# A change to a kernel

A Trainium2 kernel in raw Bass. Each change is traced through the code before it is run; then its result is given, and at the end why.

## The inputs

The reference program's inputs, by name, type and shape:

~~~text
x: float32 [4, 512, 512]
fside_BxS2xS2_0: float32 [4, 512, 512]
ctx_1024: float32 [4, 512, 256]
L0_attn_w_qa: float32 [512, 384]
L0_attn_q_norm_w: float32 [384]
L0_attn_w_qb: float32 [384, 3072]
L0_attn_w_kva: float32 [512, 192]
L0_attn_kv_norm_w: float32 [128]
L0_attn_w_kvb: float32 [128, 4096]
L0_attn_w_o: float32 [2048, 512]
L0_ffn_router_w: float32 [8, 512]
L0_ffn_w1: float32 [8, 512, 128]
L0_ffn_w2: float32 [8, 128, 512]
L0_ffn_w3: float32 [8, 512, 128]
~~~

## The kernel

This version passes the check below. Parts that the changes do not touch are left out, as marked.

~~~python
import concourse.bass as bass
from concourse import mybir
from contextlib import ExitStack
import math
B, L, D = 4, 512, 512
P = 128
TB = L // P
NT = B * TB
DC = D // P
H, DN, DR, DV = 16, 128, 64, 128
QL, KVL = 384, 128
QC = QL // P
AW = QL + KVL + DR
NPAIR = B * H // 2
# ... lines 15 to 18 left out
ROUND = 12582912.0
QMAX = 127.0
def decoder_layer(nc, x, fside, ctxw, w_qa, q_norm_w, w_qb, w_kva, kv_norm_w, w_kvb, w_o,
# ... lines 22 to 26 left out
    def sem(name):
        return es.enter_context(nc.semaphore(name))
    def at(t, off, n):
        return t[:, off:off + n]
    x1_dram = nc.dram_tensor("x_after_attention", (B, L, D), fp32, kind="Internal").ap()
    with es:
        ident16 = es.enter_context(nc.sbuf_tensor("ident16", [P, P], fp16))
        identb = es.enter_context(nc.sbuf_tensor("identb", [P, P], bf16))
        identf = es.enter_context(nc.sbuf_tensor("identf", [P, P], fp32))
        maskb = es.enter_context(nc.sbuf_tensor("maskb", [P, P], bf16))
        scal = es.enter_context(nc.sbuf_tensor("scal", [P, 40], fp32))
        banks = [es.enter_context(nc.psum_tensor(f"bank{i}", [P, 512], fp32)) for i in range(8)]
# ... lines 39 to 53 left out
        arena = es.enter_context(nc.sbuf_tensor("arena", [P, ARENA], fp32))
        place = [0]
        def take(cols, dt=fp32):
            words = cols if dt in (fp32, u32) else (cols + 1) // 2
            a = arena[:, place[0]:place[0] + words]
            place[0] += words
            assert place[0] <= ARENA, place
            return a if dt == fp32 else a.bitcast(dt)
        WA = take(2 * DC * AW, fp16)
        WQ = take(2 * QC * H * DN, fp16)
        WR = take(2 * QC * H * DR, fp16)
# ... lines 65 to 77 left out
        XA = take(TB * D)
# ... lines 79 to 85 left out
        XT = take(D)
# ... lines 87 to 108 left out
        SB = take(QC * H * (DN + DR))
# ... lines 110 to 118 left out
        const_made = sem("const_made")
        tab_in = sem("tab_in")
        wa_in, wb_in, wk_in, wo_in, nw_in = (sem(n) for n in ("wa_in", "wb_in", "wk_in", "wo_in", "nw_in"))
        normed = sem("normed")
        amax_done, amax_all, units = sem("amax_done"), sem("amax_all"), sem("units")
        wa_hi, wa_lo = sem("wa_hi"), sem("wa_lo")
        hw_hi, hw_lo = sem("hw_hi"), sem("hw_lo")
        ho_hi, ho_lo, ho_own = sem("ho_hi"), sem("ho_lo"), sem("ho_own")
        hw_t, wr_hi, wr_lo = sem("hw_t"), sem("wr_hi"), sem("wr_lo")
        hw_q, hw_o = sem("hw_q"), sem("hw_o")
        hw_qh, hw_ql, hw_oh, hw_ol = sem("hw_qh"), sem("hw_ql"), sem("hw_oh"), sem("hw_ol")
        dve_set = sem("dve_set")
        xt_in, ln_stat, ln_agg, ln_var, ln_rstd, xn_made, xn_hi, xn_lo = (
            sem(n) for n in ("xt_in", "ln_stat", "ln_agg", "ln_var", "ln_rstd", "xn_made", "xn_hi", "xn_lo"))
        xn_t, xn_te, qa_mm, kv_mm, sq_done, sv_made, srq_made = (
            sem(n) for n in ("xn_t", "xn_te", "qa_mm", "kv_mm", "sq_done", "sv_made", "srq_made"))
        cf_made, ch_hi, ch_lo, kr_own, kr_made, cn_made, ct_t, kr_t, ct_te, kr_te = (
            sem(n) for n in ("cf_made", "ch_hi", "ch_lo", "kr_own", "kr_made", "cn_made", "ct_t", "kr_t", "ct_te", "kr_te"))
        srq_pow = sem("srq_pow")
        s_mm, s_max, s_bias, s_exp, s_rc, s_hi, s_lo = (
            sem(n) for n in ("s_mm", "s_max", "s_bias", "s_exp", "s_rc", "s_hi", "s_lo"))
        pt_in = [sem(f"pt_in{k}") for k in range(TB)]
        s_r4 = sem("s_r4")
        pv_mm, o_hi, o_lo, qn_mm, qn_hi, qn_lo = (sem(n) for n in ("pv_mm", "o_hi", "o_lo", "qn_mm", "qn_hi", "qn_lo"))
        r_mm, r_swap, r_rot, r_sin, r_sum, r_own, r_hi, r_split = (
            sem(n) for n in ("r_mm", "r_swap", "r_rot", "r_sin", "r_sum", "r_own", "r_hi", "r_split"))
        tab_t, tab_made = sem("tab_t"), sem("tab_made")
        y_mm, y_added, xa_in, xa_out = sem("y_mm"), sem("y_added"), sem("xa_in"), sem("xa_out")
# ... lines 147 to 154 left out
        def rows_of(par, first, n, rows, tile):
            v = at(arena16, place_of(par) + first, n).rearrange("p (a q) -> p a q", a=rows)
# ... lines 157 to 167 left out
        def kr(par, kind, tok, n):
            return at(arena16, place_of(par) + (CT_N + CN_N + kind * L + tok), n)
# ... lines 170 to 179 left out
        def qr(par, kind, tok, n):
            return QR[:, (par * 3 + kind) * L + tok:(par * 3 + kind) * L + tok + n]
        def pt(hp, hl, kt, q, n):
            o = ((hp * TB + kt) * 2 + hl) * L + q
            return PT[:, o:o + n]
        def pt_blocks(hp, k):
            return PT[:, hp * 4096:(hp + 1) * 4096].rearrange("p (t q) -> p t q", t=2 * TB)[
                :, 0:2 * (k + 1), k * P:(k + 1) * P]
        def pf(k):
            return PF[:, k * (k + 1) // 2 * P:(k + 1) * (k + 2) // 2 * P]
        def ph(k):
            return PH[:, k * (k + 1) * P:(k + 1) * (k + 2) * P]
        def ph_part(k, hl):
            return ph(k).rearrange("p (t l c) -> p t l c", l=2, c=P)[:, :, hl, :]
        def walk(pair):
            for i in range(NPAIR):
                n = i // 2 + TB
                pair(i, i & 1, first=(i == 0), last=(i == NPAIR - 1),
                     prep=(n, (n >> 2) & 1, n & 3) if n < NT else None,
                     ahead=n + 1 if i & 1 and n + 1 < NT else None)
        def started(q):
            return not (isinstance(q, int) and q < 0)
        XALL_AT = XA_AT - (B - 1) * TB * D
        XALL = arena[:, XALL_AT:XALL_AT + NT * D]
        place[0] = 0
        WF = [take(TB * D) for _ in range(2)]
        WC = [take(TB * INNER) for _ in range(2)]
        W1S = take(E * D)
        assert place[0] <= early_free
        W3S = take(E * D)
        W1B, W3B, W2B = (take(E * D, bf16) for _ in range(3))
        moe = place[0]
        NX = [take(TB * D) for _ in range(2)]
        HF = [take(TB * D) for _ in range(2)]
# ... lines 214 to 226 stand in the diff
        sm = [take(100) for _ in range(2)]
        AMT = [t[:, 0:32] for t in sm]
# ... lines 229 to 235 stand in the diff
        place[0] = moe
        MXT = take(D)
        XT32, XTB = take(D), take(D, bf16)
        MSG = take(E * FF)
        MH = take(E * FF, bf16)
        MHT = take(E * FF, bf16)
        ms = take(100)
        m6, mmv, mcar, meps, mrs = ms[:, 0:6], ms[:, 6:8], ms[:, 8:9], ms[:, 9:10], ms[:, 10:11]
        SCO, MX, IXF, IOTA, WV, WV2 = (ms[:, 16 + 8 * k:24 + 8 * k] for k in range(6))
        IX = ms[:, 64:72].bitcast(u32)
        DZ, EZ, DEN, P1, P2, mcar2 = (ms[:, 72 + k:73 + k] for k in range(6))
        (wf_in, wc_in, w1_in, w3_in, w2_in, rw_in, w_cast) = (
            sem(n) for n in ("wf_in", "wc_in", "w1_in", "w3_in", "w2_in", "rw_in", "w_cast"))
# ... lines 249 to 258 stand in the diff
        rt_t, rt_made = sem("rt_t"), sem("rt_made")
        m_stat, m_agg, m_var, m_rstd, m_norm, m_t, m_t32, m_tb = (
            sem(n) for n in ("m_stat", "m_agg", "m_var", "m_rstd", "m_norm", "m_t", "m_t32", "m_tb"))
        m_sc, m_own, m_dz, m_ez, m_w = (sem(n) for n in ("m_sc", "m_own", "m_dz", "m_ez", "m_w"))
        m_x, m_silu, m_h, m_ht, m_hte, m_y, m_out, y_out = (
            sem(n) for n in ("m_x", "m_silu", "m_h", "m_ht", "m_hte", "m_y", "m_out", "y_out"))
        LIN = ((D, 0), (INNER, 1))
        def batch_of(r, u):
            return (r * 2 + (u + B - 1)) & (B - 1)
        def layer_of(r, l, u):
            return r * 4 + (l * 2 + u)
        def xall(n):
            return at(XALL, n * D, D)
        def load_weights(sp, u, l, b, after=None):
            w, s, done = ((fside, WF, wf_in), (ctxw, WC, wc_in))[l]
            if after is not None:
                sp.wait_ge(w_q, after * TB + TB)
                sp.wait_ge(done, 32)
            sp.dma_start(s[u].rearrange("p (t n) -> p t n", t=TB),
                         w[b].rearrange("(t p) n -> p t n", p=P)).then_inc(done, 16)
        def first_weights(sp):
            sp.wait_ge(qn_mm, 2 * NPAIR)
            for l in range(2):
                for u in range(2):
                    load_weights(sp, u, l, batch_of(0, u))
        def later_sync(sp):
            for c in range(DC):
                sp.dma_start(W1S.rearrange("p (c e f) -> p c e f", c=DC, e=E)[:, c],
                             w1[:, c * P:(c + 1) * P, :].rearrange("e p f -> p e f")).then_inc(w1_in, 16)
            sp.wait_ge(y_added, NPAIR)
            for b in range(B - 1):
                sp.dma_start(at(XALL, b * TB * D, TB * D).rearrange("p (t n) -> p t n", t=TB),
                             x1_dram[b].rearrange("(t p) n -> p t n", p=P)).then_inc(x_in[b], 16)
            sp.dma_start(RWN[0:E, :], router_w).then_inc(rw_in, 16)
            for c in range(DC):
                sp.dma_start(W3S.rearrange("p (c e f) -> p c e f", c=DC, e=E)[:, c],
                             w3[:, c * P:(c + 1) * P, :].rearrange("e p f -> p e f")).then_inc(w3_in, 16)
            sp.wait_ge(w_cast, 1)
            sp.dma_start(W1S.rearrange("p (e n) -> p e n", e=E), w2.rearrange("e p n -> p e n")).then_inc(w2_in, 16)
            for l in range(2):
                for u in range(2):
                    load_weights(sp, u, l, batch_of(1, u), layer_of(0, l, u))
            for n in range(0, NT):
                sp.wait_ge(m_out, n + 1)
                sp.dma_start(out.rearrange("b l n -> (b l) n")[n * P:(n + 1) * P, :], xall(n)).then_inc(y_out, 16)
# ... lines 304 to 310 stand in the diff
                pool.tensor_tensor(SS[u][:, 0:c], AM[u][:, 0:c], phalf[:, 0:c], ALU.pow).then_inc(c_pow, 1)
            def scaled(r, l, u):
                wid = LIN[l][0]
                W = WF[u] if l == 0 else WC[u]
                pool.wait_ge(s_row, layer_of(r, l, u) + 1)
                for t in range(TB):
                    last = pool.tensor_tensor(HF[u][:, t * D:t * D + wid], W[:, t * wid:(t + 1) * wid],
                                              WSB[u][:, 0:wid], ALU.mult)
                last.then_inc(w_scaled, 1)
            for r in range(0, B // 2):
                for u in range(2):
                    pool.wait_ge(q_var, r * 2 + u + 1)
                    pool.tensor_tensor(qrs, qeps, half, ALU.pow).then_inc(q_rstd, 1)
                    root(r, 0, u)
                for u in range(2):
                    scaled(r, 0, u)
                for u in range(2):
                    for t in range(TB):
                        pool.wait_ge(act_s, (r * 2 + u) * TB + t + 1)
                        pool.tensor_tensor(AG[u][:, t * INNER:(t + 1) * INNER],
                                           SG[u][:, t * INNER:(t + 1) * INNER],
                                           HF[u][:, t * D + INNER:(t + 1) * D], ALU.mult).then_inc(act_m, 1)
                    root(r, 1, u)
                for u in range(2):
                    scaled(r, 1, u)
                pool.wait_ge(l_out, layer_of(r, 1, 0) * TB + TB)
                pool.tensor_tensor(pcar, half[:, 0:1], half[:, 0:1], ALU.mult)
                X = at(XALL, batch_of(r, 0) * TB * D, TB * D)
                pool.tensor_tensor(X, X, HF[0], ALU.add).then_inc(x2_made, 1)
            pool.wait_ge(l_out, B * 2 * TB)
            for e in range(E):
                last = pool.memset(IOTA[:, e:e + 1], float(e))
            last.then_inc(late_const, 1)
            def rstd_of(n):
                pool.wait_ge(m_var, n + 1)
                pool.tensor_tensor(mrs, meps, half[:, 0:1], ALU.pow).then_inc(m_rstd, 1)
            def second(n):
                pool.wait_ge(m_dz, n + 1)
                pool.tensor_tensor(EZ, eone, DZ, ALU.pow).then_inc(m_ez, 1)
            rstd_of(0)
            second(0)
            rstd_of(1)
            rstd_of(2)
            second(1)
            for n in range(1, NT - 2):
                rstd_of(n + 2)
                second(n + 1)
            second(NT - 1)
        def later_act(act):
            act.preload_act_table_set("silu_and_others")
            act.wait_ge(y_added, NPAIR)
            act.wait_ge(w1_in, DC * 16)
            act.activation(W1B, W1S, ACT.Copy).then_inc(w_cast, 1)
            act.wait_ge(w3_in, DC * 16)
            act.activation(W3B, W3S, ACT.Copy).then_inc(w_cast, 1)
            def rounded(r, l, u, kind):
                wid, li = LIN[l][0], layer_of(r, l, u)
# ... lines 368 to 373 stand in the diff
                    act.wait_ge(made, li * TB + t + 1)
                    act.activation(QX[u][:, t * D:t * D + wid], rows[:, t * stride:t * stride + wid], ACT.Copy,
                                   bias=-ROUND).then_inc(done, 1)
            def transposed(r, l, u, kind):
                wid, li = LIN[l][0], layer_of(r, l, u)
                c = wid // P
                tr, te, dst = ((x_t, x_te, QXT), (w_t, w_te, QWT))[kind]
                for t in range(TB):
                    act.wait_ge(tr, li * TB + t + 1)
                    act.activation(dst[u].rearrange("p (c q) -> p c q", c=DC)[:, 0:c, t * P:(t + 1) * P],
                                   bankb[4 * u + t % 2][:, 0:wid].rearrange("p (c q) -> p c q", c=c),
                                   ACT.Copy).then_inc(te, 1)
            def output_scales(r, l, u):
                act.wait_ge(w_row, layer_of(r, l, u) + 1)
                act.activation(WSB[u], banks[4 * u + 2][:, :], ACT.Copy).then_inc(wsb_made, 1)
            def silu(r, u):
                for t in range(TB):
                    act.wait_ge(l_out, layer_of(r, 0, u) * TB + t + 1)
                    act.activation(SG[u][:, t * INNER:(t + 1) * INNER], HF[u][:, t * D:t * D + INNER], ACT.Silu)\
                        .then_inc(act_s, 1)
            for r in range(0, B // 2):
                for l in range(2):
                    for u in range(2):
                        wid, li = LIN[l][0], layer_of(r, l, u)
                        act.wait_ge(v_bc, li * 2 + 2)
                        act.activation(WSB[u][:, 0:wid], banks[4 * u + 3][:, 0:wid], ACT.Copy).then_inc(s_row, 1)
                    rounded(r, l, 0, 0)
                    rounded(r, l, 1, 0)
                    transposed(r, l, 0, 0)
                    rounded(r, l, 0, 1)
                    transposed(r, l, 1, 0)
                    transposed(r, l, 0, 1)
# ... lines 406 to 414 left out
            act.activation(W2B, W1S, ACT.Copy).then_inc(w_cast, 1)
            def front(n):
                act.wait_ge(m_t, n + 1)
                act.activation(XTB, banks[0][:, :], ACT.Copy).then_inc(m_tb, 1)
                act.activation(XT32, banks[0][:, :], ACT.Copy).then_inc(m_t32, 1)
# ... lines 420 to 424 left out
            def evac(n):
                act.wait_ge(m_ht, n + 1)
                act.activation(MHT, bankb[6], ACT.Copy).then_inc(m_hte, 1)
# ... lines 428 to 434 left out
            evac(NT - 2)
            silus(NT - 1)
            evac(NT - 1)
        def later_dve(dve):
            def chain(sem_, turn, per):
                k = [0]
                def link(ins):
                    k[0] += 1
                    assert k[0] <= per
                    ins.then_inc(sem_, 1)
                    dve.wait_ge(sem_, turn * per + k[0])
                return link
            def norm_batch(r, u):
                s = r * 2 + u
                X = at(XALL, batch_of(r, u) * TB * D, TB * D)
                for t in range(TB):
                    last = dve.bn_stats(q6[:, 6 * t:6 * t + 6], xall(batch_of(r, u) * TB + t))
                last.then_inc(q_stat, 1)
                dve.wait_ge(q_stat, s + 1)
                dve.memset(qcar, 0.0)
                for t in range(TB):
                    last = dve.bn_aggr(qmv[:, 2 * t:2 * t + 2], q6[:, 6 * t:6 * t + 6])
                last.then_inc(q_agg, 1)
                dve.wait_ge(q_agg, s + 1)
                dve.tensor_scalar(qeps, qmv.rearrange("p (t a) -> p t a", a=2)[:, :, 1], 1e-5, None, ALU.add)\
                    .then_inc(q_var, 1)
                dve.wait_ge(q_rstd, s + 1)
                for t in range(TB):
                    dve.tensor_scalar(NX[u][:, t * D:(t + 1) * D], xall(batch_of(r, u) * TB + t),
                                      qmv[:, 2 * t:2 * t + 1], qrs[:, t:t + 1], ALU.subtract, ALU.mult)\
                        .then_inc(q_norm, 1)
# ... lines 466 to 472 stand in the diff
                    dve.wait_ge(c_t, li * 2 * TB + t + 1)
                    dve.tensor_reduce(AMT[u][:, a:a + c], banks[4 * u + t % 4][:, 0:wid].rearrange("p (c q) -> p c q", c=c),
                                      AX.X, ALU.max, apply_absolute_value=True).then_inc(c_bc, 1)
                dve.wait_ge(c_bc, li * 2 * TB + 2 * TB)
                for k in range(2):
                    last = dve.tensor_reduce(am[:, 4 * k:4 * k + c],
                                             AMT[u][:, 16 * k:16 * k + 16].rearrange("p (t c) -> p c t", c=4)[:, 0:c],
                                             AX.X, ALU.max)
                link(last)
                link(dve.tensor_scalar(am, am, 1e-6, None, ALU.max))
                link(dve.reciprocal(am[:, 4:4 + c], am[:, 4:4 + c]))
# ... lines 484 to 503 stand in the diff
                        last = dve.tensor_tensor(d3[:, t, 0:wid], m3[:, t, :], banks[4 * u + 2][:, 0:wid], ALU.mult)
                    vlink(last)
                else:
# ... lines 507 to 521 stand in the diff
                q = QX[u].rearrange("p (t n) -> p t n", t=TB)[:, :, 0:wid]
                dve.wait_ge(rounded, li * TB + TB)
                dve.tensor_scalar(q, q, QMAX, -QMAX, ALU.min, ALU.max).then_inc(done, 1)
            def outputs(r, l, u):
                li = layer_of(r, l, u)
                dve.wait_ge(wsb_made, li + 1)
                dve.wait_ge(qw_r, li * TB + TB)
                for t in range(TB):
                    dve.wait_ge(l_mm, li * TB + t + 1)
                    dve.scalar_tensor_tensor(out=HF[u][:, t * D:(t + 1) * D], in0=banks[4 * u + t % 2][:, :],
                                             scalar=XM[u][:, t:t + 1], in1=WSB[u], op0=ALU.mult,
                                             op1=ALU.mult).then_inc(l_out, 1)
                if l == 1 and u == 1:
# ... lines 535 to 541 stand in the diff
                        for b in range(B - 1):
                            dve.wait_ge(x_in[b], 16)
                    norm_batch(r, u)
                    scales(r, 0, u)
                for l in range(2):
                    quantise(r, l, 0, 0)
                    quantise(r, l, 1, 0)
                    clip(r, l, 0, 0)
                    quantise(r, l, 0, 1)
                    clip(r, l, 1, 0)
                    clip(r, l, 0, 1)
                    quantise(r, l, 1, 1)
                    outputs(r, l, 0)
                    clip(r, l, 1, 1)
                    if l == 0:
                        scales(r, 1, 0)
                    outputs(r, l, 1)
                    if l == 0:
                        scales(r, 1, 1)
            dve.wait_ge(x2_made, B)
            def stats(n):
                dve.bn_stats(m6, xall(n)).then_inc(m_stat, 1)
                dve.wait_ge(m_stat, n + 1)
                dve.memset(mcar, 0.0)
                dve.bn_aggr(mmv, m6).then_inc(m_agg, 1)
                dve.wait_ge(m_agg, n + 1)
                dve.tensor_scalar(meps, mmv[:, 1:2], 1e-5, None, ALU.add).then_inc(m_var, 1)
            def apply(n):
                dve.wait_ge(m_rstd, n + 1)
                if not (n == 0):
                    dve.wait_ge(m_t, n)
                dve.tensor_scalar(MXT, xall(n), mmv[:, 0:1], mrs, ALU.subtract, ALU.mult).then_inc(m_norm, 1)
            def norm(n):
                stats(n)
                apply(n)
            def route(n):
                link = chain(m_own, n, 7)
                dve.wait_ge(m_sc, n + 1)
                link(dve.tensor_copy(SCO, banks[1][:, 0:E]))
                dve.memset(mcar2, 0.0)
                link(dve.max(MX, SCO))
                dve.tensor_tensor(DZ, MX[:, 1:2], MX[:, 0:1], ALU.subtract).then_inc(m_dz, 1)
                link(dve.max_index(IX, MX, SCO))
                link(dve.tensor_copy(IXF, IX))
                dve.wait_ge(m_ez, n + 1)
                link(dve.tensor_scalar(DEN, EZ, 1.0, None, ALU.add))
                link(dve.reciprocal(P1, DEN))
                link(dve.tensor_tensor(P2, P1, EZ, ALU.mult))
                dve.tensor_scalar(WV, IOTA, IXF[:, 0:1], P1, ALU.is_equal, ALU.mult)
                dve.tensor_scalar(WV2, IOTA, IXF[:, 1:2], P2, ALU.is_equal, ALU.mult).then_inc(m_w, 1)
                dve.wait_ge(m_w, 2 * n + 1)
                dve.tensor_tensor(WV, WV, WV2, ALU.add).then_inc(m_w, 1)
            def gate(n):
                dve.wait_ge(m_silu, n + 1)
                dve.wait_ge(m_x, 2 * n + 2)
                dve.wait_ge(m_w, 2 * n + 2)
                if not (n == 0):
                    dve.wait_ge(m_ht, n)
                for e in range(E):
                    o = (e % 4) * FF
                    last = dve.scalar_tensor_tensor(out=MH[:, e * FF:(e + 1) * FF],
                                                    in0=banks[4 + e // 4][:, o:o + FF], scalar=WV[:, e:e + 1],
                                                    in1=MSG[:, e * FF:(e + 1) * FF], op0=ALU.mult, op1=ALU.mult)
                last.then_inc(m_h, 1)
# ... lines 606 to 612 stand in the diff
            route(0)
            norm(1)
            gate(0)
            norm(2)
            route(1)
            for n in range(1, NT - 2):
                gate(n)
                stats(n + 2)
                add_out(n - 1)
                apply(n + 2)
                route(n + 1)
            gate(NT - 2)
            add_out(NT - 3)
            route(NT - 1)
            gate(NT - 1)
            add_out(NT - 2)
            add_out(NT - 1)
        def later_pe(pe):
            def channels(r, l, u):
                wid, li = LIN[l][0], layer_of(r, l, u)
                W, src = (WF[u], NX[u]) if l == 0 else (WC[u], AG[u])
                pe.wait_ge(wf_in if l == 0 else wc_in, 32 * r + 32)
                if l == 1:
                    pe.wait_ge(l_out, (li - 1) * TB)
                for t in range(2 * TB):
                    if t >= TB:
                        pe.wait_ge(q_norm if l == 0 else act_m, (r * 2 + u) * TB + t - TB + 1)
                    if t >= 4:
                        pe.wait_ge(c_bc, li * 2 * TB + t - 3)
                    for q in range(wid // P):
                        a = (W if t < TB else src)[:, (t % TB) * wid + q * P:(t % TB) * wid + (q + 1) * P]
                        last = pe.transpose(banks[4 * u + t % 4][:, q * P:(q + 1) * P], a, identf[:, :])
# ... lines 645 to 654 stand in the diff
                for t in range(TB):
                    if t == 0:
                        pe.wait_ge(clipped, li + 1)
                    if t >= 2:
                        pe.wait_ge(te, li * TB + t - 1)
                    elif kind == 1:
                        pe.wait_ge(x_te, li * TB + TB)
                    for q in range(wid // P):
                        last = pe.transpose(bankb[4 * u + t % 2][:, q * P:(q + 1) * P],
                                            QX[u][:, t * D + q * P:t * D + (q + 1) * P], identb[:, :])
# ... lines 665 to 672 stand in the diff
                        pe.wait_ge(l_out, li * TB + t - 1)
                    for q in range(c):
# ... lines 675 to 681 stand in the diff
                for l in range(2):
                    for u in range(2):
                        spread(r, l, u)
                    for u in range(2):
                        quantised_t(r, l, u, 0)
                    quantised_t(r, l, 0, 1)
                    layer(r, l, 0)
                    quantised_t(r, l, 1, 1)
                    if l == 0:
                        channels(r, 1, 0)
                    layer(r, l, 1)
                    if l == 0:
                        channels(r, 1, 1)
            pe.wait_ge(rw_in, 16)
            pe.wait_ge(x2_made, B)
            for q in range(DC):
                last = pe.transpose(banks[7][:, q * E:(q + 1) * E], RWN[0:E, q * P:(q + 1) * P], identf[0:E, 0:E])
            last.then_inc(rt_t, 1)
            pe.wait_ge(rt_made, 1)
            pe.wait_ge(w_cast, 3)
            def front(n):
                pe.wait_ge(m_norm, n + 1)
                if not (n == 0):
                    pe.wait_ge(m_t32, n)
                for q in range(DC):
                    last = pe.transpose(banks[0][:, q * P:(q + 1) * P], MXT[:, q * P:(q + 1) * P], identf[:, :])
                last.then_inc(m_t, 1)
            def router(n):
                pe.wait_ge(m_t32, n + 1)
                if not (n == 0):
                    pe.wait_ge(m_own, 7 * n - 6)
                for q in range(DC):
# ... lines 714 to 758 left out
        def _(sp):
            def load_xa(b):
                src = x[b] if isinstance(b, int) else x[bass.ds(b, 1)].rearrange("a l n -> (a l) n")
                sp.dma_start(XA.rearrange("p (t n) -> p t n", t=TB),
                             src.rearrange("(t p) n -> p t n", p=P)).then_inc(xa_in, 16)
# ... lines 764 to 778 left out
            def load_xt(n):
# ... lines 780 to 782 left out
                src = xf[n * P:(n + 1) * P, :] if isinstance(n, int) else xf[n * P:(n + 1) * P, :]
                sp.dma_start(XT, src).then_inc(xt_in, 16)
            def store_xa(b):
                sp.wait_ge(y_added, 8 * b + 8)
                dst = x1_dram[b] if isinstance(b, int) else x1_dram[bass.ds(b, 1)].rearrange("a l n -> (a l) n")
                sp.dma_start(dst.rearrange("(t p) n -> p t n", p=P),
# ... lines 789 to 799 left out
            for i in range(NPAIR):
                for g in range(8):
# ... lines 802 to 809 left out
                    if i == NPAIR - 1 and g == 3:
# ... lines 811 to 813 left out
        def _(pool):
# ... lines 815 to 817 left out
            for t, fill in ((ident16, 1.0), (identb, 1.0), (identf, 1.0)):
# ... lines 819 to 822 left out
            for t in (ident16, identb, identf):
# ... lines 824 to 833 left out
            def bias(G, g):
# ... lines 835 to 840 left out
            def rope_sum(i):
                pool.wait_ge(r_rot, i + 1)
                pool.wait_ge(r_sin, i + 1)
                pool.tensor_tensor(RT1, RT1, RSW, ALU.add).then_inc(r_sum, 1)
# ... lines 845 to 847 left out
            def pair(i, j, first=False, last=False, prep=None, ahead=None):
                G = 8 * i
                for g in range(8):
                    bias(G + g, g)
# ... lines 852 to 907 left out
        def _(act):
            act.preload_act_table_set("exp_and_others")
            def split_rope(k):
                src = SB.rearrange("p (c h n) -> p c h n", c=QC, h=H)[:, :, 8 * k:8 * k + 8, DN:DN + DR]
                dst = WR[:, 0:QC * H * DR].rearrange("p (c h n) -> p c h n", c=QC, h=H)[:, :, 8 * k:8 * k + 8, :]
                for c in range(QC):
                    last = act.activation(dst[:, c], src[:, c], ACT.Copy, scale=ainv[:, 3:4])
                last.then_inc(wr_hi, 1)
            def split_head(h, hp):
# ... lines 917 to 919 left out
                act.activation(HBT[:, hp * 768:hp * 768 + 384], banks[0][:, 0:384], ACT.Copy, scale=ainv[:, 3:4])
                for kv in range(2):
                    last = act.activation(HKT[:, hp * 512 + kv * 256:hp * 512 + kv * 256 + P],
                                          banks[1][:, kv * P:(kv + 1) * P], ACT.Copy, scale=ainv[:, 1 + kv:2 + kv])
                last.then_inc(hw_hi, 1)
            def split_out(h, hp):
                if not (h < 2):
                    act.wait_ge(hw_o, h - 1)
                act.activation(HO[:, hp * 1024:hp * 1024 + D], at(SO, h * D, D), ACT.Copy,
                               scale=ainv[:, 4:5]).then_inc(ho_hi, 1)
            def head_products(h, hp):
                act.wait_ge(hw_q, h + 1)
                q3 = WQ[:, 0:QC * H * DN].rearrange("p (c n) -> p c n", c=QC)
                act.activation(q3[:, :, h * DN:(h + 1) * DN], banks[2][:, 0:384].rearrange("p (c n) -> p c n", c=QC),
                               ACT.Copy).then_inc(hw_qh, 1)
                act.wait_ge(hw_o, h + 1)
                act.activation(wo(0, h), banks[3][:, :], ACT.Copy).then_inc(hw_oh, 1)
            def prep_hi(n):
# ... lines 938 to 940 left out
                act.activation(XH[:, 0:D], XN, ACT.Copy).then_inc(xn_hi, 1)
            def prep_te(n, bank=P_BANK):
                act.wait_ge(xn_t, n + 1)
                act.activation(XNT, bank16[bank][:, :], ACT.Copy).then_inc(xn_te, 1)
# ... lines 945 to 950 left out
            def prep_scale(n):
# ... lines 952 to 954 left out
                act.activation(CF[:, 0:QL], banks[P_BANK][:, 0:QL], ACT.Copy, scale=srq[:, 0:1])
                act.activation(CF[:, QL:QL + KVL], banks[Y_BANK][:, 0:KVL], ACT.Copy,
                               scale=srq[:, 1:2]).then_inc(cf_made, 1)
            def prep_cn(n, par, tile):
                act.wait_ge(ch_lo, n + 1)
                act.activation(part_cn(par, tile), CH.rearrange("p (l c) -> p l c", l=2)[:, :, QL:QL + KVL],
                               ACT.Copy).then_inc(cn_made, 1)
            def exps(G, g):
# ... lines 963 to 967 left out
                act.activation(pf(k), banks[S_BANKS[G % 3]][:, 0:n], ACT.Exp, bias=NB[:, k:k + 1], scale=sc_exp,
                               accum_out=SUM[:, k:k + 1]).then_inc(s_exp, 1)
            def out_hi(Hd):
                gpar, slot = (Hd >> 3) & 1, Hd & 7
                act.wait_ge(pv_mm, Hd + 1)
                act.activation(ot(gpar, 0, slot, 0, L), banks[O_BANK][:, :], ACT.Copy).then_inc(o_hi, 1)
            def qn_hi_(Hd, h):
                act.wait_ge(qn_mm, Hd + 1)
                act.activation(qn(h, 0, 0, L), banks[Q_BANK][:, :], ACT.Copy).then_inc(qn_hi, 1)
            def rope_swap(i):
# ... lines 978 to 980 left out
                for a in range(0, P, 64):
                    for o in (0, 32):
                        last = act.activation(RSW[a + o:a + o + 32, :], banks[R_BANK][a + 32 - o:a + 64 - o, :], ACT.Copy)
                last.then_inc(r_swap, 1)
            def rope_hi(i, par):
# ... lines 986 to 988 left out
                act.activation(RHI, RT1, ACT.Copy).then_inc(r_own, 1)
                for h in range(2):
                    o = (par * 3 + h) * L
                    for a in range(0, P, DR):
                        last = act.activation(QR[a:a + DR, o:o + L], RT1[h * DR:(h + 1) * DR, :], ACT.Copy)
                last.then_inc(r_hi, 1)
            def pair(i, j, first=False, last=False, prep=None, ahead=None):
                G = 8 * i
# ... lines 997 to 1041 left out
            def norm_weights(c):
# ... lines 1043 to 1045 left out
                act.activation(w, w, ACT.Copy, scale=qnw[:, c:c + 1]).then_inc(normed, 1)
            prep_hi(0)
            act.wait_ge(units, 1)
            act.activation(WA[:, 0:DC * AW], SA, ACT.Copy, scale=ainv[:, 0:1]).then_inc(wa_hi, 1)
# ... lines 1050 to 1053 left out
            act.activation(COST, banks[0][:, :], ACT.Copy).then_inc(tab_made, 1)
            act.activation(SINT, banks[1][:, :], ACT.Copy).then_inc(tab_made, 1)
# ... lines 1056 to 1097 left out
            out_hi(2 * NPAIR - 1)
            later_act(act)
        @block.vector
        def _(dve):
# ... lines 1102 to 1106 left out
            def units_of_latents():
                dve.wait_ge(amax_all, 1)
                own(dve.tensor_scalar(amx[:, 0:3], amx[:, 0:3], 1e-30, None, ALU.max))
                own(dve.reciprocal(ainv[:, 0:3], amx[:, 0:3]))
                own(dve.tensor_tensor(uk, amx[:, 0:1], amx[:, 1:2], ALU.max))
                own(dve.reciprocal(ainv[:, 1:2], uk))
# ... lines 1113 to 1120 left out
            def units_of_heads():
                dve.wait_ge(amax_all, 2)
                own(dve.tensor_scalar(amx[:, 3:5], amx[:, 3:5], 1e-30, None, ALU.max))
                own(dve.reciprocal(ainv[:, 3:5], amx[:, 3:5]))
                own(dve.tensor_scalar(sc_exp, uk, amx[:, 3:4], 1.0 / math.sqrt(DN + DR), ALU.mult, ALU.mult))
                dve.tensor_scalar(sc_y, amx[:, 2:3], amx[:, 4:5], 1.0 / PSCALE, ALU.mult, ALU.mult).then_inc(units, 1)
            def split_rope(k):
                dve.wait_ge(wr_hi, k + 1)
                src = SB.rearrange("p (c h n) -> p c h n", c=QC, h=H)[:, :, 8 * k:8 * k + 8, DN:DN + DR]
                hi, lo = (WR[:, l * QC * H * DR:(l + 1) * QC * H * DR].rearrange("p (c h n) -> p c h n", c=QC, h=H)
                          [:, :, 8 * k:8 * k + 8, :] for l in range(2))
                for c in range(QC):
                    last = dve.scalar_tensor_tensor(out=lo[:, c], in0=src[:, c], scalar=ainv[:, 3:4], in1=hi[:, c],
# ... lines 1134 to 1154 left out
            def prep_ln(n):
                if n < TB:
                    dve.wait_ge(xa_in, 16)
                    src = XA[:, n * D:(n + 1) * D]
                else:
                    dve.wait_ge(xt_in, 16 * (n - TB) + 16)
                    src = XT
                dve.bn_stats(st6, src).then_inc(ln_stat, 1)
# ... lines 1163 to 1166 left out
                dve.tensor_scalar(veps, mv[:, 1:2], 1e-5, None, ALU.add).then_inc(ln_var, 1)
            def prep_xn(n):
                dve.wait_ge(ln_rstd, n + 1)
                src = XA[:, n * D:(n + 1) * D] if n < TB else XT
                dve.tensor_scalar(XN, src, mv[:, 0:1], rstd, ALU.subtract, ALU.mult).then_inc(xn_made, 1)
# ... lines 1172 to 1174 left out
            def prep_var(n):
                dve.wait_ge(sq_done, n + 1)
                dve.tensor_scalar(sv[:, 0:1], ssq[:, 0:1], ua2[:, 0:1], 1e-6, ALU.mult, ALU.add)
                dve.tensor_scalar(sv[:, 1:2], ssq[:, 1:2], ua2[:, 1:2], 1e-6, ALU.mult, ALU.add).then_inc(sv_made, 1)
# ... lines 1179 to 1192 left out
            def prep_rope_sum(n):
                dve.wait_ge(kr_own, 4 * n + 1)
                dve.tensor_tensor(KF[:, 0:DR], KF[:, 0:DR], KF[:, DR:2 * DR], ALU.add).then_inc(kr_own, 1)
# ... lines 1196 to 1223 left out
            def row_scale(G, g):
                k = g & 3
                dve.wait_ge(s_exp, G + 1)
                dve.reciprocal(RC[:, k:k + 1], SUM[:, k:k + 1]).then_inc(s_rc, 1)
# ... lines 1228 to 1256 left out
            def add_y(q):
# ... lines 1258 to 1260 left out
                dve.scalar_tensor_tensor(out=xa, in0=banks[Y_BANK][:, :], scalar=sc_y, in1=xa, op0=ALU.mult,
                                         op1=ALU.add).then_inc(y_added, 1)
            def pair(i, j, first=False, last=False, prep=None, ahead=None):
                G = 8 * i
# ... lines 1265 to 1368 left out
            def largest(dst, src):
                return dve.tensor_reduce(dst, src, AX.X, ALU.max, apply_absolute_value=True)
# ... lines 1371 to 1444 left out
            row_scale(8 * NPAIR - 1, 7)
            probs_hi(NPAIR - 1, 7)
            probs_lo(8 * NPAIR - 1, 7)
            out_lo(2 * NPAIR - 2)
            out_lo(2 * NPAIR - 1)
            for q in range(NPAIR - 5, NPAIR):
# ... lines 1451 to 1453 left out
        def _(pe):
            pe.wait_ge(const_made, 12)
            def transpose_head(h):
# ... lines 1457 to 1461 left out
                for c in range(QC):
                    o = c * H * (DN + DR) + h * (DN + DR)
                    pe.transpose(banks[0][:, c * P:(c + 1) * P], SB[:, o:o + DN], identf[:, :])
                for kv in range(2):
                    last = pe.transpose(banks[1][:, kv * P:(kv + 1) * P], at(SK, h * 256 + kv * P, P), identf[:, :])
# ... lines 1467 to 1489 left out
            def prep_mm(n):
                pe.wait_ge(xn_te, n + 1)
                for lo, wid, bank, done in ((0, QL, P_BANK, qa_mm), (QL, KVL + DR, Y_BANK, kv_mm)):
                    k = 0
                    for c in range(DC):
                        for a, b in TRI:
                            w = (b * DC + c) * AW + lo
                            last = pe.matmul(banks[bank][:, 0:wid], XNT[:, (a * DC + c) * P:(a * DC + c + 1) * P],
                                             WA[:, w:w + wid], start=(k == 0), stop=(k == 3 * DC - 1))
# ... lines 1499 to 1526 left out
            def rope_tables():
                pe.wait_ge(tab_in, 32)
                for n in range(2 * TB):
                    last = pe.transpose(banks[n // TB][:, n % TB * P:(n % TB + 1) * P], ROPEF[:, n * P:(n + 1) * P],
                                        identf[:, :])
# ... lines 1532 to 1573 left out
            def project(q, heads, prep=None):
                gp = (q >> 2) & 1
                if heads[0] == 0:
                    pe.wait_ge(o_lo, 8 * (q >> 2) + 8)
                    if not (q == 0):
                        pe.wait_ge(y_added, q)
# ... lines 1580 to 1587 left out
            def pair(i, j, first=False, last=False, prep=None, ahead=None):
                for g in range(8):
# ... lines 1590 to 1597 left out
                    if (j, g) == (0, 2):
                        if prep is not None:
                            if started(i - 5):
                                pe.wait_ge(y_added, i - 4)
# ... lines 1602 to 1681 left out
            values(NPAIR - 1, 1)
            project(NPAIR - 5, range(5, GH))
            for q in range(NPAIR - 4, NPAIR):
                project(q, range(GH))
            later_pe(pe)
def rope_table():
# ... lines 1688 to 1694 left out
    scale = 0.1 * math.log(factor) + 1.0
    c, s = np.cos(ang) * scale, np.sin(ang) * scale
# ... lines 1697 to 1702 left out
def kernel(**inputs):
# ... lines 1704 to 1709 left out
    for name in _INS + ['rope_table']:
        a = rope_table() if name == 'rope_table' else _np.ascontiguousarray(inputs[name])
        arrays[f"in_{name}"] = a
        args.append(nc.dram_tensor(f"in_{name}", a.shape, _mybir.dt.from_np(a.dtype), kind="ExternalInput").ap())
    args.append(nc.dram_tensor("out_0", (B, L, D), _mybir.dt.float32, kind="ExternalOutput").ap())
# ... lines 1715 to 1717 left out
~~~

## The check

Each version is built for the chip and then run in the instruction-level simulator with its race detector on. The run must end, and the outputs must be finite and agree with the reference within bounds. A version can fail by a data race, a semaphore race, a deadlock, NaN or inf, wrong values, a read of memory that it has not written, or a refusal by the build. The simulator fills memory that was never written with NaN and refuses most reads of bytes that still belong to an earlier tile.

## Change 1, to the kernel above

~~~diff
--- before.py
+++ after.py
@@ -214,13 +214,11 @@
         WSB = [take(D) for _ in range(1)]
         assert place[0] <= XALL_AT
         place[0] = XALL_AT + NT * D
-        ones = take(P)
         SG = [take(TB * INNER) for _ in range(2)]
         AG = [take(TB * INNER) for _ in range(2)]
         QX = [take(TB * D, bf16) for _ in range(2)]
         QXT = [take(DC * L, bf16) for _ in range(2)]
         QWT = [take(DC * L, bf16) for _ in range(2)]
-        DIAG = [take(2 * D) for _ in range(2)]
         WSB.append(take(D))
         RWN = take(D)
         RT = take(DC * E)
@@ -229,7 +227,7 @@
         AM = [t[:, 32:40] for t in sm]
         SS, RS = [t[:, 40:44] for t in sm], [t[:, 44:48] for t in sm]
         XM, WM = [t[:, 48:52] for t in sm], [t[:, 52:56] for t in sm]
-        IV = [t[:, 56:60] for t in sm]
+        IV = [(t[:, 56:60], t[:, 86:90]) for t in sm]
         q6, qmv, qcar = sm[0][:, 60:84], sm[1][:, 60:68], sm[1][:, 68:69]
         pcar = sm[0][:, 84:85]
         qeps, qrs = sm[1][:, 70:74], sm[1][:, 74:78]
@@ -249,10 +247,9 @@
         x_in = [sem(f"x_in{b}") for b in range(B - 1)]
         late_const = sem("late_const")
         q_stat, q_agg, q_var, q_rstd, q_norm = (sem(n) for n in ("q_stat", "q_agg", "q_var", "q_rstd", "q_norm"))
-        c_t, c_max, c_own, c_pow, c_diag, c_bc = (sem(n) for n in ("c_t", "c_max", "c_own", "c_pow", "c_diag", "c_bc"))
+        c_t, c_max, c_own, c_pow, c_inv, c_bc = (sem(n) for n in ("c_t", "c_max", "c_own", "c_pow", "c_inv", "c_bc"))
         x_q, x_t, x_te, w_q, w_t, w_te = (sem(n) for n in ("x_q", "x_t", "x_te", "w_q", "w_t", "w_te"))
-        qx_r, qw_r, v_diag, v_bc, v_own, l_mm, l_out = (
-            sem(n) for n in ("qx_r", "qw_r", "v_diag", "v_bc", "v_own", "l_mm", "l_out"))
+        qx_r, qw_r, v_bc, l_mm, l_out = (sem(n) for n in ("qx_r", "qw_r", "v_bc", "l_mm", "l_out"))
         w_row, s_row, w_scaled, qx_c, qw_c, x_own, w_own = (
             sem(n) for n in ("w_row", "s_row", "w_scaled", "qx_c", "qw_c", "x_own", "w_own"))
         act_s, act_m, wsb_made, x2_made = sem("act_s"), sem("act_m"), sem("wsb_made"), sem("x2_made")
@@ -304,7 +301,6 @@
             sp.wait_ge(y_out, 16 * NT)
         def later_pool(pool):
             pool.wait_ge(y_added, NPAIR)
-            pool.memset(ones, 1.0).then_inc(late_const, 1)
             def root(r, l, u):
                 c = LIN[l][0] // P
                 pool.wait_ge(c_max, layer_of(r, l, u) + 1)
@@ -368,6 +364,14 @@
                 made, done = ((x_q, qx_r), (w_q, qw_r))[kind]
                 stride = wid if kind == 0 else D
                 rows = (NX[u] if l == 0 else AG[u]) if kind == 0 else HF[u]
+                iv = IV[u][kind]
+                if kind == 0:
+                    act.wait_ge(x_own, li * 4 + 4)
+                else:
+                    act.wait_ge(w_own, li * 3 + 3)
+                for t in range(TB):
+                    w = rows[:, t * stride:t * stride + wid]
+                    act.activation(w, w, ACT.Copy, bias=ROUND, scale=iv[:, t:t + 1]).then_inc(made, 1)
                 if kind == 1:
                     act.wait_ge(x_t, li * TB + TB)
                 for t in range(TB):
@@ -466,7 +470,7 @@
             def scales(r, l, u):
                 wid, li = LIN[l][0], layer_of(r, l, u)
                 c = wid // P
-                link = chain(c_own, li, 5)
+                link = chain(c_own, li, 4)
                 am = AM[u]
                 for t in range(2 * TB):
                     a = (TB + t if t < TB else t - TB) * 4
@@ -484,20 +488,16 @@
                 dve.tensor_tensor(am[:, 0:c], am[:, 0:c], am[:, 4:4 + c], ALU.mult).then_inc(c_max, 1)
                 dve.wait_ge(c_pow, li + 1)
                 link(dve.tensor_scalar(SS[u][:, 0:c], SS[u][:, 0:c], 1e-6, None, ALU.max))
-                link(dve.reciprocal(RS[u][:, 0:c], SS[u][:, 0:c]))
-                for k, v in ((0, RS[u]), (1, SS[u])):
-                    for q in range(c):
-                        last = dve.tensor_scalar(DIAG[u][:, k * D + q * P:k * D + (q + 1) * P], identf[:, :],
-                                                 v[:, q:q + 1], None, ALU.mult)
-                last.then_inc(c_diag, 1)
+                dve.reciprocal(RS[u][:, 0:c], SS[u][:, 0:c]).then_inc(c_inv, 1)
             def quantise(r, l, u, kind):
                 wid, li = LIN[l][0], layer_of(r, l, u)
-                vlink = chain(*((x_own, w_own)[kind], li, (4, 3)[kind]))
+                own_ = (x_own, w_own)[kind]
+                vlink = chain(own_, li, (4, 3)[kind])
                 src = (NX[u] if l == 0 else AG[u]) if kind == 0 else (WF[u] if l == 0 else WC[u])
-                dst, sc, made = ((src, XM[u], x_q), (HF[u], WM[u], w_q))[kind]
+                dst, sc = ((src, XM[u]), (HF[u], WM[u]))[kind]
                 m3 = src.rearrange("p (t n) -> p t n", t=TB)
                 d3 = dst.rearrange("p (t n) -> p t n", t=TB)
-                iv = IV[u]
+                iv = IV[u][kind]
                 if kind == 0:
                     dve.wait_ge(v_bc, li * 2 + 1)
                     for t in range(TB):
@@ -507,15 +507,7 @@
                     dve.wait_ge(w_scaled, li + 1)
                 vlink(dve.tensor_reduce(sc, d3[:, :, 0:wid], AX.X, ALU.max, apply_absolute_value=True))
                 vlink(dve.tensor_scalar(sc, sc, 1e-6, 1.0 / QMAX, ALU.max, ALU.mult))
-                vlink(dve.reciprocal(iv, sc))
-                for t in range(TB):
-                    dve.tensor_scalar(d3[:, t, 0:wid], d3[:, t, 0:wid], iv[:, t:t + 1], ROUND,
-                                      ALU.mult, ALU.add).then_inc(made, 1)
-                if kind == 1:
-                    for q in range(TB):
-                        last = dve.tensor_scalar(DIAG[u][:, q * P:(q + 1) * P], identf[:, :], WM[u][:, q:q + 1],
-                                                 None, ALU.mult)
-                    last.then_inc(v_diag, 1)
+                dve.reciprocal(iv, sc).then_inc(own_, 1)
             def clip(r, l, u, kind):
                 wid, li = LIN[l][0], layer_of(r, l, u)
                 rounded, done = ((qx_r, qx_c), (qw_r, qw_c))[kind]
@@ -535,7 +527,6 @@
                     dve.wait_ge(l_out, li * TB + TB)
                     X = at(XALL, batch_of(r, u) * TB * D, TB * D)
                     dve.tensor_tensor(X, X, HF[u], ALU.add).then_inc(x2_made, 1)
-            dve.wait_ge(late_const, 1)
             for r in range(0, B // 2):
                 for u in range(2):
                     if u == 1:
@@ -606,7 +597,7 @@
             def add_out(n):
                 dve.wait_ge(m_y, n + 1)
                 dve.tensor_tensor(xall(n), banks[7][:, :], xall(n), ALU.add).then_inc(m_out, 1)
-            dve.wait_ge(late_const, 2)
+            dve.wait_ge(late_const, 1)
             dve.wait_ge(rt_t, 1)
             dve.tensor_copy(RT, banks[7][:, 0:DC * E]).then_inc(rt_made, 1)
             norm(0)
@@ -645,10 +636,12 @@
                     last.then_inc(c_t, 1)
             def spread(r, l, u):
                 wid, li = LIN[l][0], layer_of(r, l, u)
-                pe.wait_ge(c_diag, li + 1)
-                for k in range(2):
-                    pe.matmul(banks[4 * u + 2 + k][:, 0:wid], ones, DIAG[u][:, k * D:k * D + wid],
-                              start=True, stop=True).then_inc(v_bc, 1)
+                pe.wait_ge(c_inv, li + 1)
+                for k, v in ((0, RS[u]), (1, SS[u])):
+                    for q in range(wid // P):
+                        last = pe.matmul(banks[4 * u + 2 + k][:, q * P:(q + 1) * P], v[:, q:q + 1].to_broadcast([P, P]),
+                                         identf[:, :], start=True, stop=True)
+                    last.then_inc(v_bc, 1)
             def quantised_t(r, l, u, kind):
                 wid, li = LIN[l][0], layer_of(r, l, u)
                 clipped, done, te = ((qx_c, x_t, x_te), (qw_c, w_t, w_te))[kind]
@@ -665,8 +658,11 @@
                     last.then_inc(done, 1)
             def layer(r, l, u):
                 c, li = LIN[l][0] // P, layer_of(r, l, u)
-                pe.wait_ge(v_diag, li + 1)
-                pe.matmul(banks[4 * u + 2][:, :], ones, DIAG[u][:, 0:D], start=True, stop=True).then_inc(w_row, 1)
+                pe.wait_ge(w_own, li * 3 + 3)
+                for q in range(TB):
+                    last = pe.matmul(banks[4 * u + 2][:, q * P:(q + 1) * P], WM[u][:, q:q + 1].to_broadcast([P, P]),
+                                     identf[:, :], start=True, stop=True)
+                last.then_inc(w_row, 1)
                 pe.wait_ge(w_te, li * TB + TB)
                 for t in range(TB):
                     if t >= 2:
@@ -675,7 +671,7 @@
                         last = pe.matmul(banks[4 * u + t % 2][:, :], QXT[u][:, q * L + t * P:q * L + (t + 1) * P],
                                          QWT[u][:, q * L:(q + 1) * L], start=(q == 0), stop=(q == c - 1))
                     last.then_inc(l_mm, 1)
-            pe.wait_ge(late_const, 1)
+            pe.wait_ge(y_added, NPAIR)
             for r in range(0, B // 2):
                 for u in range(2):
                     channels(r, 0, u)
~~~

### Trace

1. The hunks in order.
- Arena: `ones` (P words) and `DIAG` (2 of 2*D words) are no longer taken, so later buffers slide down.
- `IV[u]` becomes a pair, `t[:, 56:60]` and `t[:, 86:90]` of `sm[u]`.
- Semaphores: `c_diag` becomes `c_inv`; `v_diag` and `v_own` go.
- Pool: the memset of `ones` with its `late_const` increment goes.
- Act `rounded`: new wait on `x_own`/`w_own`, then four in-place activations with `scale=iv`, `bias=ROUND`, each incrementing `x_q`/`w_q`.
- DVE `scales`: chain of 4 instead of 5, no diagonals, `c_inv` on the reciprocal.
- DVE `quantise`: `iv` per kind, the scale-and-round loop and diagonals gone, the reciprocal increments `own_` without a wait.
- DVE: `dve.wait_ge(late_const, 1)` before the round loop goes; the later wait for 2 becomes 1.
- PE `spread` and `layer`: broadcast columns as stationary operand against `identf`, into banks 4u+2 and 4u+3.
- PE: start wait becomes `y_added >= NPAIR`.

2. Space and aliases. The late layout takes less of the arena. In `sm` (100 words), sm[0] uses up to 84:85 and sm[1] up to 74:78 on the printed lines, so 86:90 is free in both. No overlap.

3. Chain counts. `scales`: links are the reduce, the max on `am`, the reciprocal of `am`, and the max on `SS`: 4, matching `chain(c_own, li, 4)`. `quantise` kind 0: the bank product, reduce, tensor_scalar are 3 links, and the reciprocal's plain increment makes 4 per layer; kind 1 gives 2 links plus 1, total 3. Layers arrive as li 0, 1, 2, ..., so for li=0 Act waits `x_own >= 4`, for li=1 8, for the last layer li=7 32. `w_own` gives 3, 6, ..., 24. Can the next quantise's first increment meet Act's wait for 4? It is on the same DVE queue, which the Trainium skill's PSUM page calls strict FIFO, behind the reciprocal. The fourth increment is the reciprocal's.

4. Does Act read `iv` and the rows safely? `iv` is written by the reciprocal, whose increment Act awaits. The rows were last written by the product (kind 0, linked) or by Pool `scaled` (kind 1, through `w_scaled`), both before that reciprocal. The second Act loop waits `made >= li*TB + t + 1`, set by Act's own first loop: for li=0 values 1 to 4, for li=7 29 to 32. So the Act read after its own write has a wait.

5. Rewrites. `iv` of kind 0 for the same u is rewritten two layers on, after `clip` waited for `qx_r >= li*4+4`, and these rounds follow Act's reads of `iv`. For kind 1, `outputs` waits `qw_r` before writing `HF[u]`. The split of `IV` matters: quantise(r,l,0,1) comes after clip(0,0), and each kind now has its own four words anyway.

6. Broadcast matmuls. `v[:, q:q+1].to_broadcast([P, P])` is a stationary operand with K=128 and M=128; out[m, n] = sum over k of v[k]*identf[k, n] = v[n] on every row, the same result as ones times diagonal. Both operands are fp32 in SBUF, output 128 fp32 columns of a bank. Each q has `start=True`: by the PSUM page this clears bits over the bank, not data, and each q's group is a single matmul on disjoint columns, so earlier columns stay. For wid=D, q=0..3 covers 512 columns; `v_bc` still gets 2 per layer.

7. Readers of `SS`, `RS`, `WM`. `c_inv` follows the linked max on `SS`, so both are ready for PE. `SS[u]` is next written by Pool `root(r,1,u)`; before that Pool passed `s_row` in `scaled`, which Act sets after `v_bc >= li*2+2`. `RS[u]` is next written by DVE after `v_bc >= li*2+1` in `quantise`. `WM[u]` is next written after `outputs` waited `wsb_made`, itself after `w_row`. Bank 4u+2 is rewritten in `layer` after `w_own`, and the kind 0 product on that bank precedes it on DVE. All ordered.

8. Cycles. Act's rounded(1,0) needs quantise(1,0), which DVE issues before clip(0,0); Act's rounded(0,1) needs quantise(0,1), after clip(0,0), which needs only Act's rounded(0,0). No cycle in the printed part; lines 406 to 414 are left out, so the rest of Act's order is not visible.

9. `late_const`. Pool now increments it once, at `IOTA`; the DVE wait of 1 before `norm(0)` matches. The removed DVE wait at loop start is another matter. Formerly Pool did `pool.wait_ge(y_added, NPAIR)` and then incremented, so DVE's wait implied that all 32 `add_y` had completed. PE received `pe.wait_ge(y_added, NPAIR)` in its place; what does DVE have?

10. First DVE work after the change: r=0, u=0. The `x_in` waits stand under `if u == 1:`. So `norm_batch(0, 0)` begins at once with `dve.bn_stats(q6[...], xall(batch_of(0, 0) * TB + t))`. batch_of(0,0) = (0+0+3)&3 = 3, so xall(12) to xall(15). `XALL_AT = XA_AT - (B - 1) * TB * D` makes these exactly the four tiles of `XA`. The last writer is `add_y`, `out=xa, ... .then_inc(y_added, 1)`, on DVE itself.

11. Which of those writes are ordered already? PE's `project(q)` waits `y_added >= q` at head 0. If `add_y(q)` waits for project(q)'s `y_mm` (lines 1258 to 1260 left out), add_y(31) implies 31 additions complete. The 32nd, add_y(31), has no waiter on DVE before the statistics. With eight additions per batch over four tiles, it writes the last tile, xall(15), which bn_stats reads at t=3. Between stand three bn_stats, none with a wait. Lines 1451 to 1453 are left out; they have room for the `add_y` call, the `later_dve` call and the block decorator, so no further wait shows.

12. Does queue order close it? The Trainium skill's VectorE page says the DRAIN does not make a same-engine read after write safe; it asks for a semaphore, though it also measured that one intervening DVE op removed the stale read. Three intervening ops may keep the values right on silicon, but they are no ordering edge. The kernel waits at the like place later: `dve.wait_ge(x2_made, B)` before `stats` reads what DVE added. `q_stat` only comes after the reads.

13. Weighing. The quantiser move, the `IV` split and the broadcast matmuls close under their waits. The one opening is the dropped `late_const` wait on DVE: bn_stats on the last tile of `XA` against add_y(31), present on every schedule, met before any new quantiser code. The forecast is a data race report at the start of the late DVE phase; the doubt is whether the detector takes DVE's own queue order as enough.

Verdict before the run: it fails with a data race (chance of passing: 24 in 100).

### Result

The version failed with a data race.

~~~text
RaceCondition: Single-core race (core 0)
READ(arena) without proper synchronization with prior op WRITE(arena) which is DVE instruction #1931, but this READ is only synchronized with DVE instructions through #1930.
Prior Instruction I-8342 : DVE TensorScalarPtr wait:S[xa_in]>=64 out=[dt.float32@arena_set+37376:[[52400, 128], [1, 512]]] in=[dt.float32@bank4_set:[[512, 128], [1, 512]], dt.float32@scal_set+25:[[40, 128], [1, 1]], dt.float32@arena_set+37376:[[52400, 128], [1, 512]]] op0=AluOpType.mult reverse0=False op1=AluOpType.add reverse1=False apply_transpose=False is_tensor_scalar_addr=False is_scalar_tensor_tensor=True is_tensor_tensor_scan=False negate_second_output=False  update:S[y_added]++1
Current Instruction I-8346 : DVE BNStats out=[dt.float32@arena_set+49262:[[52400, 128], [1, 6]]] in=[dt.float32@arena_set+37376:[[52400, 128], [1, 512]]]  update:S[q_stat]++1
~~~

## Trying a fix

Steps 10 to 12 found it. The prior write I-8342, DVE instruction #1931, is the last `add_y`; the current read I-8346 is the `bn_stats` at t=3, both on `arena` from 37376, with DVE synchronized only through #1930. A DVE wait on `y_added` for `NPAIR` must replace the dropped one.

~~~diff
--- before.py
+++ after.py
@@ -528,4 +528,5 @@
                     X = at(XALL, batch_of(r, u) * TB * D, TB * D)
                     dve.tensor_tensor(X, X, HF[u], ALU.add).then_inc(x2_made, 1)
+            dve.wait_ge(y_added, NPAIR)
             for r in range(0, B // 2):
                 for u in range(2):
~~~

The wait stands before the round loop and is met only when all 32 additions have completed, so every tile of `XA` is ordered before its statistics. The increments precede it on the same queue and need nothing later, so it adds no cycle and changes no count. The risk is a fault of the new quantiser that the early stop hid; `x_own`, `w_own`, `x_q` and `w_q` balance on the printed lines, but Act's left-out order keeps some doubt. Chance of passing: 86 in 100.

The patched version passed the check.

The pass confirms that a completion wait on `y_added` closes the race, and that the moved rounding, the `IV` pair and the broadcast matmuls pass together with it; none was tested alone, and the patched version was not run on a chip. The patch cures the fault and keeps all of the change. It gives up only the start of the first three `bn_stats` before the last addition completes. No printed line shows the same slip elsewhere.

## Why change 1 failed

Queue order on DVE does not by itself prove an earlier instruction complete when a later one issues, even where DVE reads back its own write. The rule comes from the message and the Trainium skill's VectorE page. Before the change, Pool ran `pool.wait_ge(y_added, NPAIR)` and then incremented `late_const`, and `dve.wait_ge(late_const, 1)` carried that to DVE. The change removed both and gave a wait on `y_added` to PE alone.

That page also measured one intervening DVE op removing the stale read, and three `bn_stats` stand between here; so the chip would likely give right values, though nothing guarantees it (not run).

The trace in hindsight. Steps 9 to 12 decided it and hold. Step 11 rested on a conditional about left-out lines ("If `add_y(q)` waits") and on a guess about lines 1451 to 1453. The message bears out what it drew from them, since it has DVE synchronised through #1930 and not with the last addition, but it does not show the wait on `y_mm`. Step 5 is wrong that the split of `IV` matters for the order: `clip` waits for all of Act's rounds of kind 0 before `quantise` of kind 1 for the same u, and `outputs` waits on `qw_r` before the next layer of that u, so one set of four words would also have been ordered. The result settles step 13's doubt: the detector does not take DVE's queue order as enough. The patched version's pass settles step 8's open doubt about a cycle in the left-out Act lines, in the simulator only.

To carry over. When a change removes a semaphore increment or a wait, list every engine that waited and what earlier completions that wait implied, including that of the engine's own last write to bytes it reads next. Each one that is still needed must follow from a wait, one that remains or one that is added, or from an explicit drain.
